# A change to a kernel

A Trainium2 kernel in raw Bass. Each change is traced through the code before it is run; then its result is given, and at the end why.

## The inputs

From the reference program:

~~~python
kernel_name = 'mk_vit_tower_d2_tok_img256_r4_a0c09e'
~~~

The reference program's inputs, by name, type and shape:

~~~text
x: float32 [8, 3, 128, 128]
L0_tok_Wp: float32 [768, 64]
L0_tok_bp: float32 [64]
L0_tok_W1: float32 [2, 64]
L0_tok_b1: float32 [64]
L0_tok_W2: float32 [64, 64]
L0_tok_b2: float32 [64]
L0_attn_Wq: float32 [512, 64]
L0_attn_Wk: float32 [64, 64]
L0_attn_Wv: float32 [64, 64]
L0_attn_Wo: float32 [64, 512]
L0_ffn_attention_mask: float32 [8, 1, 1, 1024]
L0_ffn_wr: float32 [64, 1]
L0_ffn_br: float32 [1]
L0_ffn_w1: float32 [64, 256]
L0_ffn_b1: float32 [256]
L0_ffn_w2: float32 [256, 64]
L0_ffn_b2: float32 [64]
L1_attn_edge_index: int32 [2, 16384]
L1_attn_edge_attr: float32 [16384, 3]
L1_attn_Wq: float32 [64, 64]
L1_attn_bq: float32 [64]
L1_attn_Wk: float32 [64, 64]
L1_attn_bk: float32 [64]
L1_attn_Wv: float32 [64, 64]
L1_attn_bv: float32 [64]
L1_attn_Wo: float32 [64, 64]
L1_attn_bo: float32 [64]
L1_attn_We: float32 [3, 8]
L1_attn_be: float32 [8]
L1_ffn_router_w: float32 [8, 64]
L1_ffn_w1: float32 [8, 64, 64]
L1_ffn_b1: float32 [8, 64]
L1_ffn_w2: float32 [8, 64, 64]
L1_ffn_b2: float32 [8, 64]
~~~

## The kernel

This version passes the check below. Parts that the changes do not touch are left out, as marked.

~~~python
import numpy as np
import concourse.bass as bass
from concourse import mybir
from contextlib import ExitStack
P = 128
BATCH, CH, SIDE, PATCH = 8, 3, 128, 16
NP = SIDE // PATCH
TOK = NP * NP
D = 64
HEADS = 8
HD = D // HEADS
EXPERTS = 8
# ... lines 13 to 16 left out
FIELDS = {
    "wp": [("Wp", P, KX * D)],
    "pos": [("posW2", D + 2, D), ("posW1", 3, D), ("grid", 3, P)],
    "ident": [("ident", P, P)],
    "attn0": [("Wq0", P, 4 * D), ("Wk0", P, D), ("WoT", P, 4 * D), ("col_idx", P, 1), ("row_pow", P, 2)],
    "both": [("WvT", D, 2 * D), ("w1f", D, HID), ("wr", D, 1), ("Wq1", D, 2 * P), ("Wk1", D, 2 * P), ("Wv1", D, D)],
    "mid": [("w2f", P, HID // P * D), ("b2f", 1, D), ("ones_row", 1, P), ("br", P, 1),
# ... lines 24 to 33 stand in the diff
    fp32 = mybir.dt.float32
    bf16 = mybir.dt.bfloat16
    i32 = mybir.dt.int32
    u32 = mybir.dt.uint32
    ALU = mybir.AluOpType
    ACT = mybir.ActivationFunctionType
    X = mybir.AxisListType.X
    NT = BATCH * TOK
    SLOTS = NT // P
    HALF = NT // 2
    EDGES = I["L1_attn_edge_index"].shape[1]
    ROWE = EDGES // P
    KSEL = max(1, TOK // 2) - 1
    EPS = 1e-5
# ... lines 48 to 51 left out
    with ctx:
        def sb(name, shape, dt=fp32):
            return ctx.enter_context(nc.sbuf_tensor(name, shape, dt))
        def sem(name):
            return ctx.enter_context(nc.semaphore(name))
        pack = {g: sb(f"pack_{g}", [P, width(g)]) for g in FIELDS}
        at = {}
        for g, fields in FIELDS.items():
            o = 0
            for name, parts, n in fields:
                at[name] = pack[g][0:P if g in TWICE else parts, o:o + n]
# ... lines 63 to 65 left out
        ident = at["ident"]
# ... lines 67 to 69 left out
        w1f, b2f, ones_row, wr, br, b1f = at["w1f"], at["b2f"], at["ones_row"], at["wr"], at["br"], at["b1f"]
        w2f = at["w2f"].rearrange("p (k d) -> p k d", d=D)
        eye2, earlier = at["eye2"], at["earlier"]
        WqP = at["Wq1"].rearrange("d (g n) -> d g n", g=2)
        WkP = at["Wk1"].rearrange("d (g n) -> d g n", g=2)
        Wv1, Wo1, bv_rep, bo_rep, WeB, bq1, bk1 = (at[n] for n in ("Wv1", "Wo1", "bv_rep", "bo_rep", "We", "bq1", "bk1"))
        rwT, b2e, b1e = at["rwT"], at["b2e"], at["b1e"]
        w1e = at["w1e"].rearrange("d (e f) -> d e f", f=D)
        w2e = at["w2e"].rearrange("p (q d) -> p q d", d=D)
# ... lines 79 to 85 stand in the diff
        ident_h = sb("ident_h", [P, P], bf16)
        ones_h = sb("ones_h", [P, D], bf16)
        mean64 = sb("mean64", [P, P])
        centre = sb("centre", [P, P])
        swap = sb("swap", [P, P])
# ... lines 91 to 93 left out
        ids = sb("ids", [P, ROWE], i32)
# ... lines 95 to 99 left out
        edge = sb("edge", [TOK, 4])
        edge_u = sb("edge_u", [TOK, 1], u32)
        attr = sb("attr", [TOK, 4])
        attrT = sb("attrT", [4, TOK])
        biasP = sb("biasP", [TOK, 2, P])
# ... lines 105 to 116 stand in the diff
        q0 = sb("q0", [P, 2, 4, HALF])
# ... lines 118 to 133 stand in the diff
        WoS = sb("WoS", [P, SLOTS, HEADS, D])
        hid = sb("hid", [P, 2, NT])
        wdiag = sb("wdiag", [P, 4, TOK])
        wcol = sb("wcol", [P, 4])
        gap = sb("gap", [P, 4, TOK])
        gate_bar = sb("gate_bar", [P, TOK])
        qT1 = sb("qT1", [P, 2, NT])
        kT1 = sb("kT1", [P, 2, NT])
        vB = sb("vB", [P, BATCH, 4, 2 * (HD + 1)])
        top1 = sb("top1", [P, SLOTS, HEADS])
        E1 = sb("E1", [P, SLOTS, HEADS, TOK])
        ET = sb("ET", [P, SLOTS, 4, P])
        rden = sb("rden", [P, SLOTS, HEADS])
        ctxn = sb("ctxn", [P, SLOTS, D])
        ctxT = sb("ctxT", [D, NT])
# ... lines 149 to 159 stand in the diff
        comb3 = sb("comb3", [P, SLOTS, 3, EXPERTS], bf16)
        comb3T = sb("comb3T", [3 * EXPERTS, NT], bf16)
        ge = sb("ge", [P, 4, NT])
# ... lines 163 to 174 stand in the diff
        s_key, s_keyT = sem("key_ready"), sem("keyT_ps")
        s_edge, s_attrT, s_attrT_ev = sem("edge_ready"), sem("attrT_ps"), sem("attrT_ready")
        s_eb, s_biasP, s_kb, s_kb_ev = sem("edgebias_ps"), sem("biasP_ready"), sem("kbias_ps"), sem("kbias_ready")
        s_emb = sem("emb_ps")
        s_h, s_hc, s_sq, s_var, s_lv, s_rs, s_x = (sem("h_ready"), sem("centred_ps"), sem("square_ready"), sem("variance_ps"),
                                                   sem("log_ready"), sem("scale_ready"), sem("x_ready"))
        s_xs, s_xs_ev = sem("swapped_ps"), sem("swapped_ready")
        s_q0, s_q0_a, s_q0_v, s_v0, s_v0_ev = (sem("q0_ps"), sem("q0_ready_act"), sem("q0_ready_dve"), sem("v0_ps"),
                                               sem("v0_ready"))
        s_sc0, s_mx0, s_sub0, s_exp0 = sem("scores0_ps"), sem("max0_done"), sem("shifted0_ps"), sem("exp0_done")
        s_shift, s_wosa, s_gbar = sem("shift_ready"), sem("wos2_ready"), sem("gate_bar_ready")
        s_sum0, s_rinv, s_wos, s_wosd = sem("sum0_done"), sem("rinv_ready"), sem("wos_ready"), sem("wos3_ready")
        s_m0, s_m0_ev, s_o0 = sem("mix0_ps"), sem("mix0_ready"), sem("attn0_ps")
# ... lines 188 to 204 stand in the diff
        block = ctx.enter_context(nc.Block())
        def bc(ap, axis, n):
            u = ap.unsqueeze(axis)
            shape = list(u.shape)
            shape[axis] = n
            return u.broadcast_to(shape)
        @block.sync
        def _(sp):
            def load(dst, src, s):
                sp.dma_start(dst, src).then_inc(s, 16)
            load(pack["wp"][:, :], packs["wp"], in_wp)
            load(Xt[:, :, 0:2, :], packs["x"][:, :, 0:2, :], in_x[0])
            load(Xt[:, :, 4:6, :], packs["x"][:, :, 4:6, :], in_x[2])
            sp.wait_ge(in_wp, 16)
            load(pack["attn0"][:, :], packs["attn0"], in_attn0)
# ... lines 220 to 230 stand in the diff
        def _(pool):
            gp = nc.gpsimd
            gp.iota(iota16[:, :, :], [[1, 16], [0, P]], base=0, channel_multiplier=0,
                    allow_small_or_imprecise_dtypes=True).then_inc(const_edge, 1)
            gp.memset(mean64[:, :], 0.0).then_inc(s_blk, 1)
            pool.wait_ge(s_blk, 1)
            for c in range(2):
                half = slice(c * D, (c + 1) * D)
# ... lines 239 to 245 stand in the diff
            pool.wait_ge(in_attn0, 16)
            gp.tensor_copy(row_pow[:, :], row_pow_f).then_inc(const_edge, 1)
            gp.tensor_copy(ident_h[:, :], ident).then_inc(const_moe, 1)
            gp.memset(ones_h[:, :], 1.0).then_inc(const_l1, 1)
            gp.memset(biasP[:, :, :], 0.0).then_inc(const_l1, 1)
            gp.memset(attr[:, :], 1.0).then_inc(const_l1, 1)
            gp.memset(vB[:, :, :, :], 0.0).then_inc(const_l1, 1)
            pool.wait_ge(const_l1, 4)
            for u in range(2):
                gp.memset(vB[u * TOK:(u + 1) * TOK, :, :, u * (HD + 1) + HD:u * (HD + 1) + HD + 1], 1.0).then_inc(const_l1, 1)
                pool.wait_ge(const_l1, 5 + u)
            def scaled_Wo(s):
                pool.wait_ge(s_rinv, s + 1)
                for u in {2: (0,), 3: (1,)}.get(s, (0, 1)):
                    gp.tensor_tensor(WoS[:, s, 4 * u:4 * u + 4, :].rearrange("p (b n) d -> p b n d", b=2),
                                     bc(WoT[:, 2 * u:2 * u + 2, :], 1, 2),
                                     bc(top0[:, 2, s, 4 * u:4 * u + 4].rearrange("p (b n) -> p b n", b=2), 3, D),
                                     ALU.mult).then_inc(s_wos, 1)
# ... lines 264 to 268 left out
            gp.indirect_dma_start(out=attr[:, 0:3], out_offset=None, in_=I["L1_attn_edge_attr"],
                                  in_offset=bass.IndirectOffsetOnAxis(ap=edge_u[:, 0:1], axis=0)).then_inc(in_attr, 16)
            pool.wait_ge(in_mid, 16)
            gp.tensor_scalar(gate_bar[:, :], earlier, -2e-38, None, ALU.mult).then_inc(s_gbar, 1)
            pool.wait_ge(s_h, 2)
            pool.wait_ge(s_x, 2)
# ... lines 275 to 292 stand in the diff
            act.dma_start(ids[:, :], I["L1_attn_edge_index"][1, :].rearrange("(p e) -> p e", p=P)).then_inc(in_ids, 16)
            act.dma_start(pack["pos"][0:D + 2, :], packs["pos"][0:D + 2, :]).then_inc(in_pos, 16)
            act.dma_start(Xt[:, :, 2:4, :], packs["x"][:, :, 2:4, :]).then_inc(in_x[1], 16)
# ... lines 296 to 302 stand in the diff
                act.wait_ge(s_var, k + 1)
                sc.activation(lv[k][:, :], V[:, 0:HALF], ACT.Ln, bias=eps[:, 0:1]).then_inc(s_lv, 1)
                act.wait_ge(s_lv, k + 1)
                sc.activation(rs[k][:, :], lv[k][:, :], ACT.Exp, scale=-0.5).then_inc(s_rs, 1)
            act.wait_ge(s_posh, 1)
            sc.activation(posh[0:D, :], B[4][0:D, 0:P], ACT.Relu).then_inc(s_posh_ev, 1)
            act.wait_ge(s_emb, 1)
            sc.activation(hT[0][:, :], B[0][:, 0:HALF], ACT.Copy).then_inc(s_h, 1)
            deviation(0)
            for u in range(2):
                act.wait_ge(s_q0, 2 * u + 1)
                sc.activation(q0[:, 0, 2 * u:2 * u + 2, :], B[4 + u][:, :].rearrange("p (q t) -> p q t", q=2),
                              ACT.Copy).then_inc(s_q0_a, 1)
            act.wait_ge(s_v0, 1)
            sc.activation(v0[:, :, :], psum[:, 2:4, 0:HALF], ACT.Copy).then_inc(s_v0_ev, 1)
            def mixed(s):
                act.wait_ge(s_m0, s + 1)
                sc.activation(M0[:, s, :], B[2 * s][:, 0:D], ACT.Copy).then_inc(s_m0_ev, 1)
            act.wait_ge(s_shift, 1)
            for i in range(HEADS):
                ins = sc.activation(E0[:, 0, i, :], B[i // 4][:, i % 4 * TOK:(i % 4 + 1) * TOK], ACT.Exp,
                                    bias=shift[:, i:i + 1], scale=SC0)
            ins.then_inc(s_exp0, 1)
            for s in range(1, SLOTS):
                act.wait_ge(s_sub0, s)
                sc.activation(E0[:, s, :, :].rearrange("p (m q) t -> p m (q t)", m=2), psum[:, 2 * s:2 * s + 2, 0:HALF],
# ... lines 329 to 331 left out
            for i in range(4, HEADS):
                ins = sc.activation(WoS[:, 2, i, :], WoT[:, 2 + i % 2, :], ACT.Copy, scale=top0[:, 2, 2, i:i + 1])
# ... lines 334 to 337 left out
            act.wait_ge(in_mid, 16)
            sc.activation(bq_scaled[:, :], bq1, ACT.Copy, scale=SC0).then_inc(s_bq, 1)
            deviation(1)
            sc.preload_act_table(ACT.Gelu_apprx_tanh)
            for k in range(2):
                act.wait_ge(s_hid, k + 1)
                sc.activation(hid[:, k, :].rearrange("p (c t) -> p c t", c=2), psum[:, 2 * k:2 * k + 2, 0:HALF],
                              ACT.Gelu_apprx_tanh, bias=b1f[:, k:k + 1]).then_inc(s_gelu, 1)
            sc.preload_act_table_set("natural_log_exp_and_others")
            deviation(2)
            act.wait_ge(s_bq, 1)
            for c in range(2):
                act.wait_ge(s_q1, c + 1)
                for g in range(2):
                    sc.activation(qT1[:, g, c * HALF:(c + 1) * HALF], B[4 + 2 * c][:, g * HALF:(g + 1) * HALF],
                                  ACT.Identity, bias=bq_scaled[:, g:g + 1], scale=SC0).then_inc(s_q1_ev, 1)
            def exp1(s):
                act.wait_ge(s_sub1, s + 1)
                sc.activation(E1[:, s, :, :], E1[:, s, :, :], ACT.Exp).then_inc(s_exp1, 1)
            def et_copy(s):
                act.wait_ge(s_et, s + 1)
                bank = B[(2, 3, 6, 2)[s]]
                sc.activation(ET[:, s, :, :].rearrange("p q n -> p (q n)"), bank[:, :], ACT.Copy).then_inc(s_et_ev_a, 1)
            exp1(0)
            exp1(1)
            et_copy(0)
            et_copy(1)
# ... lines 365 to 390 stand in the diff
            step = [0]
            def link(ins):
                step[0] += 1
                ins.then_inc(s_vec, 1)
                dve.wait_ge(s_vec, step[0])
            ve.memset(warm[:, :], 0.0).then_inc(s_warm, 1)
            ve.memset(posh[D:D + 2, :], 1.0).then_inc(s_warm, 1)
            dve.wait_ge(in_ids, 16)
            link(ve.tensor_scalar(idf[:, 0, :], ids[:, :], 0.0, float(TOK), ALU.is_lt, ALU.mult))
            link(ve.tensor_tensor(idf[:, 1, :], ids[:, :], idf[:, 0, :], ALU.add))
            link(ve.tensor_scalar(idf[:, 2, :], idf[:, 1, :], float(TOK), -1.0, ALU.min, ALU.max))
            for k in range(4):
                ins = ve.tensor_scalar(idb[:, k, :], idf[:, 2, :], float(-16 * k), None, ALU.add)
            link(ins)
            dve.wait_ge(const_edge, 1)
            def hot(k):
                ve.tensor_tensor(onehot[:, 16 * k:16 * k + 16, :], bc(idb[:, k, :], 1, 16), iota16[:, :, :],
                                 ALU.is_equal).then_inc(s_hot, 1)
            hot(0)
            dve.wait_ge(in_ident, 16)
            dve.wait_ge(s_blk, 3)
            ve.tensor_tensor(centre[:, :], ident, mean64[:, :], ALU.subtract).then_inc(s_centre, 1)
            hot(1)
# ... lines 414 to 420 stand in the diff
            dve.wait_ge(s_g, 1)
            ve.tensor_copy(G[:, 0:HEADS:2, :], B[6][:, 0:256].rearrange("p (q c) -> p q c", c=D)).then_inc(s_g_ev, 1)
            ve.tensor_copy(G[:, 1:HEADS:2, :], B[5][:, 0:256].rearrange("p (q c) -> p q c", c=D)).then_inc(s_g_ev, 1)
            normal(0)
            dve.wait_ge(s_expo, 4)
# ... lines 426 to 432 left out
            def softmax0_max(s):
                S = psum[:, 2 * s:2 * s + 2, 0:HALF].rearrange("p m (q t) -> p m q t", t=TOK)
                dve.wait_ge(s_sc0, s + 1)
                ve.tensor_reduce(top0[:, 0, s, :].rearrange("p (m q) -> p m q", m=2), S, X, ALU.max,
                                 negate=True).then_inc(s_mx0, 1)
            def softmax0_sum(s):
                dve.wait_ge(s_exp0, s + 1)
                ve.tensor_reduce(top0[:, 1, s, :], E0[:, s, :, :], X, ALU.add).then_inc(s_sum0, 1)
# ... lines 441 to 444 left out
            ve.tensor_scalar(shift[:, :], top0[:, 0, 0, :], SC0, None, ALU.mult).then_inc(s_shift, 1)
# ... lines 446 to 450 left out
            dve.wait_ge(in_attn0, 16)
            link(ve.tensor_scalar(last[:, 0, :], expo[:, :, 1], 0.0, 128.0, ALU.is_gt, ALU.mult))
            link(ve.tensor_tensor(last[:, 1, :], last[:, 0, :], expo[:, :, 1], ALU.add))
            link(ve.tensor_tensor(last[:, 2, :], last[:, 1, :], expo[:, :, 0], ALU.max))
            ve.tensor_scalar(last[:, 0, :], last[:, 2, :], float(D), col_idx, ALU.mult, ALU.add).then_inc(s_key, 1)
# ... lines 456 to 458 left out
            link(ve.tensor_reduce(edge[:, 0:1], B[3][0:TOK, 0:P], X, ALU.max))
            link(ve.tensor_scalar(edge[:, 1:2], edge[:, 0:1], float(ABSENT), None, ALU.is_ge))
            link(ve.tensor_scalar(edge_u[:, 0:1], edge[:, 0:1], float(-ABSENT), 0.0, ALU.add, ALU.max))
# ... lines 462 to 464 left out
            ve.tensor_tensor(WoS[:, 3, 0:4, :].rearrange("p (b n) d -> p b n d", b=2),
                             bc(WoT[:, 0:2, :], 1, 2),
                             bc(top0[:, 2, 3, 0:4].rearrange("p (b n) -> p b n", b=2), 3, D),
                             ALU.mult).then_inc(s_wosd, 1)
            dve.wait_ge(s_h, 1)
            dve.wait_ge(s_o0, 4)
            for b in range(2):
# ... lines 472 to 477 stand in the diff
            link(ve.tensor_scalar(wB[:, :, :].rearrange("p b n -> p (b n)"), B[4][:, 0:HALF], br, None, ALU.add))
            link(ve.tensor_tensor(wdiag[:, :, :], wB[:, :, :], bc(eye2, 1, 4), ALU.mult))
            link(ve.tensor_reduce(wcol[:, :], wdiag[:, :, :], X, ALU.add))
            link(ve.tensor_tensor(gap[:, :, :], wB[:, :, :], bc(wcol[:, :], 2, TOK), ALU.subtract))
            dve.wait_ge(s_gbar, 1)
            ve.tensor_tensor(ahead_h[:, :, :], gap[:, :, :], bc(gate_bar[:, :], 1, 4), ALU.is_gt).then_inc(s_cmp, 1)
# ... lines 484 to 486 left out
            ve.scalar_tensor_tensor(gateB[:, :], B[5][:, 0:HALF], float(TOK - 1 - KSEL), wB[:, :, :].rearrange("p b n -> p (b n)"),
                                    ALU.is_gt, ALU.mult).then_inc(s_gate, 1)
            dve.wait_ge(s_gate, 1)
            dve.wait_ge(s_y, 1)
            ve.tensor_tensor(yG[:, :], B[6][:, 0:HALF], gateB[:, :], ALU.mult).then_inc(s_yg, 1)
            dve.wait_ge(s_eb, 1)
            dve.wait_ge(const_l1, 2)
            ve.tensor_scalar(biasP[:, :, :].rearrange("j g (h k) -> j g h k", h=4)[:, :, :, HD:HD + 1].rearrange("j g h k -> j g (h k)"),
                             B[7][0:TOK, D:D + HEADS].rearrange("j (g h) -> j g h", g=2), edge[:, 1:2], None, ALU.mult).then_inc(s_biasP, 1)
            normal(2)
            dve.wait_ge(s_kb, 1)
            for g in range(2):
                ins = ve.tensor_scalar(kbias[:, g, :], B[7][:, g * TOK:(g + 1) * TOK], bk1[:, g:g + 1],
                                       None, ALU.add)
            ins.then_inc(s_kb_ev, 1)
            dve.wait_ge(s_kb_ev, 1)
            for c in range(2):
                dve.wait_ge(s_k1, c + 1)
                for g in range(2):
                    ve.tensor_tensor(kT1[:, g, c * HALF:(c + 1) * HALF].rearrange("p (b n) -> p b n", n=TOK),
                                     B[5 + 2 * c][:, g * HALF:(g + 1) * HALF].rearrange("p (b n) -> p b n", n=TOK),
                                     bc(kbias[:, g, :], 1, 4), ALU.add).then_inc(s_k1_ev, 1)
            dve.wait_ge(const_l1, 6)
            def softmax1_shift(s):
                c, j = s // 2, s % 2
                S = psum[:, 4 * c:4 * c + 4, j * P:(j + 1) * P].rearrange("p q (g t) -> p q g t", t=TOK)
                top = top1[:, s, :].rearrange("p (q g) -> p q g", g=2)
                dve.wait_ge(s_sc1, c + 1)
                ve.tensor_reduce(top, S, X, ALU.max).then_inc(s_mx1, 1)
                dve.wait_ge(s_mx1, s + 1)
                ve.tensor_tensor(E1[:, s, :, :].rearrange("p (q g) t -> p q g t", g=2), S, bc(top, 3, TOK),
                                 ALU.subtract).then_inc(s_sub1, 1)
            for s in range(SLOTS):
                softmax1_shift(s)
            dve.wait_ge(s_v1, 2)
            for u in range(2):
                half = slice(u * TOK, (u + 1) * TOK)
                ins = ve.tensor_tensor(vB[half, :, :, u * (HD + 1):u * (HD + 1) + HD].rearrange("p (c b) q k -> p c b q k", c=2),
                                       psum[half, 0:2, 0:HALF].rearrange("p c (b q k) -> p c b q k", b=4, k=HD)[:, :, :, 4 * u:4 * u + 4, :],
                                       bc(bc(bv_rep[half, :].rearrange("p (q k) -> p q k", k=HD)[:, 4 * u:4 * u + 4, :], 1, 4), 1, 2),
                                       ALU.add)
            ins.then_inc(s_v1_ev, 1)
            dve.wait_ge(s_et, 4)
            ve.tensor_copy(ET[:, 3, :, :].rearrange("p q n -> p (q n)"), B[2][:, :]).then_inc(s_et_ev_v, 1)
            for c in range(2):
                sl = slice(2 * c, 2 * c + 2)
                C = (B[4], B[5])[c][:, 0:2 * HEADS * (HD + 1)].rearrange("p (s q k) -> p s q k", s=2, k=HD + 1)
                dve.wait_ge(s_av, c + 1)
                link(ve.reciprocal(rden[:, sl, :], C[:, :, :, HD]))
                for g in range(2):
# ... lines 537 to 578 stand in the diff
            link(ve.tensor_reduce(esum[:, :], esel[:, :, :], X, ALU.add))
            ve.scalar_tensor_tensor(lgd[:, :, :], lg[:, :, :], 2.0, bc(esum[:, :], 2, EXPERTS), ALU.mult,
                                    ALU.subtract).then_inc(s_lgd, 1)
            link(ve.tensor_scalar(mhalf[:, :, :].rearrange("p s e -> p (s e)"), erank[:, :], 2.0, 0.5, ALU.is_lt, ALU.mult))
            dve.wait_ge(s_lgt, 1)
            ve.scalar_tensor_tensor(comb[:, :, :], lgt[:, :, :], 1.0, mhalf[:, :, :], ALU.add, ALU.mult).then_inc(s_comb, 1)
            ve.scalar_tensor_tensor(comb3[:, :, 0, :], lgt[:, :, :], 1.0, mhalf[:, :, :], ALU.add, ALU.mult).then_inc(s_comb, 1)
            dve.wait_ge(s_comb, 2)
            link(ve.tensor_tensor(comb3[:, :, 1, :], comb[:, :, :], comb3[:, :, 0, :], ALU.subtract))
            link(ve.tensor_tensor(part[:, :, :], comb3[:, :, 0, :], comb3[:, :, 1, :], ALU.add))
            ve.tensor_tensor(comb3[:, :, 2, :], comb[:, :, :], part[:, :, :], ALU.subtract).then_inc(s_comb, 1)
            dve.wait_ge(s_c3, 1)
            ve.tensor_copy(comb3T[:, :], C3[:, :]).then_inc(s_c3_ev, 1)
# ... lines 592 to 600 stand in the diff
            rows = [slice(c * D, (c + 1) * D) for c in range(2)]
            def tr(o, i, n):
                return nc.tensor.transpose(o, i, ident[0:n, 0:n])
            def keep_clock(bank, n):
                for _ in range(n):
                    mm(B[bank][:, :], lhsT=warm[:, 0:P], rhs=warm[:, :], start=True, stop=True)
            pe.wait_ge(s_warm, 1)
            keep_clock(1, WARM)
            pe.wait_ge(in_wp, 16)
            def embed(i):
                pe.wait_ge(in_x[i], 16)
                for q in range(2 * i, 2 * i + 2):
                    for c in range(2):
                        mm(B[0][rows[c], 0:HALF], lhsT=Wp[:, q, :], rhs=Xt[:, c, q, :], start=(q == 0), stop=False)
            pe.wait_ge(in_pos, 16)
# ... lines 616 to 619 left out
            pe.wait_ge(s_warm, 2)
            for c in range(2):
                mm(B[0][rows[c], 0:HALF], lhsT=posW2, rhs=bc(posh[:, :], 1, 2), start=False, stop=False)
            pe.wait_ge(in_x[2], 16)
            for q in range(4, KX):
                for c in range(2):
                    ins = mm(B[0][rows[c], 0:HALF], lhsT=Wp[:, q, :], rhs=Xt[:, c, q, :], start=False, stop=(q == KX - 1))
            ins.then_inc(s_emb, 1)
            def last_rows(k):
                pe.wait_ge(s_hot, k + 1)
                pe.wait_ge(const_edge, 2)
# ... lines 631 to 633 left out
            pe.wait_ge(in_attn0, 16)
# ... lines 635 to 641 left out
            mm(B[1][:, 0:HALF], lhsT=centre[:, :], rhs=hT[0][:, :], start=True, stop=True).then_inc(s_hc, 1)
            last_rows(0)
            pe.wait_ge(s_sq, 1)
            mm(B[2][:, 0:HALF], lhsT=mean64[:, :], rhs=sq[0][:, :], start=True, stop=True).then_inc(s_var, 1)
# ... lines 646 to 648 left out
            pe.wait_ge(s_x, 1)
            mm(B[1][:, 0:HALF], lhsT=swap[:, :], rhs=xC[0][:, :], start=True, stop=True).then_inc(s_xs, 1)
# ... lines 651 to 659 left out
            pe.wait_ge(in_both, 32)
# ... lines 661 to 726 left out
            tr(B[3][0:TOK, 0:P], last[:, 0, :], P).then_inc(s_keyT, 1)
# ... lines 728 to 738 left out
            mm(B[7][:, 0:HALF], lhsT=centre[:, :], rhs=hT[1][:, :], start=True, stop=True).then_inc(s_hc, 1)
            keep_clock(2, 2)
            pe.wait_ge(s_sq, 2)
            mm(B[0][:, 0:HALF], lhsT=mean64[:, :], rhs=sq[1][:, :], start=True, stop=True).then_inc(s_var, 1)
            pe.wait_ge(in_mid, 16)
# ... lines 744 to 747 left out
            pe.wait_ge(s_x, 2)
# ... lines 749 to 758 left out
            pe.wait_ge(const_l1, 3)
            tr(B[7][0:4, 0:TOK], attr[:, :], TOK).then_inc(s_attrT, 1)
# ... lines 761 to 767 left out
            pe.wait_ge(const_l1, 1)
# ... lines 769 to 778 left out
            mm(B[0][:, 0:HALF], lhsT=centre[:, :], rhs=yG[:, :], start=False, stop=True).then_inc(s_hc, 1)
# ... lines 780 to 784 left out
            pe.wait_ge(s_sq, 3)
            mm(B[1][:, 0:HALF], lhsT=mean64[:, :], rhs=sq[2][:, :], start=True, stop=True).then_inc(s_var, 1)
            keep_clock(4, 5)
            pe.wait_ge(s_x, 3)
# ... lines 789 to 810 left out
            def values1(c):
                pe.wait_ge(s_sub1, 2)
                for b in range(4):
                    for u in range(2):
                        ins = mm(B[c][rows[u], b * D:(b + 1) * D], lhsT=xC[2][rows[c], b * TOK:(b + 1) * TOK],
                                 rhs=Wv1[rows[c], :], start=True, stop=True)
                ins.then_inc(s_v1, 1)
            def probsT(s):
                pe.wait_ge(s_exp1, s + 1)
                bank = B[(2, 3, 6, 2)[s]]
                for q in range(4):
                    ins = tr(bank[:, q * P:(q + 1) * P], E1[:, s, 2 * q:2 * q + 2, :], P)
# ... lines 823 to 838 left out
            keep_clock(4, 8)
# ... lines 840 to 845 left out
            keep_clock(7, 4)
            probsT(2)
            pe.wait_ge(s_v1_ev, 1)
            context(0)
            keep_clock(7, 3)
# ... lines 851 to 922 stand in the diff
    import concourse.bacc as _bacc
    from concourse import mybir as _mybir
    from concourse.bass_utils import run_bass_kernel_spmd as _run
    nc = _bacc.Bacc("TRN2", target_bir_lowering=False, num_devices=1)
    I = {name: _np.asarray(value) for name, value in inputs.items()}
# ... lines 928 to 944 left out
    e8 = _np.arange(EXPERTS)
    sel3 = _np.zeros((3 * EXPERTS, EXPERTS, D), f4)
    sel3[_np.arange(3 * EXPERTS), _np.tile(e8, 3)] = 1
    wo = I["L0_attn_Wo"].reshape(D, TOK, 2, 2, 2)
    fields = {
# ... lines 950 to 953 left out
        "ident": _np.eye(P, dtype=f4),
# ... lines 955 to 990 left out
        for name, rows, cols in parts:
# ... lines 992 to 997 left out
    packs = {}
    for name in list(arrays):
        a = arrays.pop(name)
        arrays[f"in_{name}_dram"] = a
        packs[name] = nc.dram_tensor(f"in_{name}_dram", a.shape, _mybir.dt.from_np(a.dtype), kind="ExternalInput").ap()
# ... lines 1003 to 1014 left out
~~~

## The check

Each version is built for the chip and then run in the instruction-level simulator with its race detector on. The run must end, and the outputs must be finite and agree with the reference within bounds. A version can fail by a data race, a semaphore race, a deadlock, NaN or inf, wrong values, a read of memory that it has not written, or a refusal by the build. The simulator fills memory that was never written with NaN and refuses most reads of bytes that still belong to an earlier tile. The race detector takes semaphore waits and drains, with what follows from them, as order. Queue order serves between TensorE's matmuls and transposes, except in the row-tile case below; on another engine it does not order a compute instruction's write after an earlier compute instruction's read, whatever the distance. It also counts as data races, when nothing orders them, two engines on one PSUM bank and 32-partition quadrant, reads included; two matmuls from different row tiles of one tiling mode into one bank and quadrant; and two Pool instructions in which different Q7 cores both read or both write the same 16 partitions, the cores being counted from each operand's start partition. A wait on an engine's compute instruction covers its earlier compute instructions. Most reads of SBUF or PSUM bytes last written under another tensor's name are refused, padding included.

## Change 1, to the kernel above

~~~diff
--- before.py
+++ after.py
@@ -24,10 +24,11 @@
             ("b1f", P, HID // P), ("eye2", P, TOK), ("earlier", P, TOK),
             ("Wo1", D, D), ("bv_rep", P, D), ("bo_rep", P, D), ("We", 4, HEADS),
             ("bq1", P, 2), ("bk1", P, 2)],
-    "moe": [("rwT", D, EXPERTS), ("w1e", D, EXPERTS * D), ("w2e", P, EXPERTS // 2 * D), ("b2e", EXPERTS, D),
+    "expert": [("rwT", D, EXPERTS), ("w1e", D, EXPERTS * D)],
+    "moe": [("w2e", P, EXPERTS // 2 * D), ("b2e", EXPERTS, D),
             ("b1e", P, EXPERTS // 2), ("earlier8", P, EXPERTS * EXPERTS), ("sel3", 3 * EXPERTS, EXPERTS * D)],
 }
-TWICE = ("both",)
+TWICE = ("both", "expert")
 def width(group):
     return sum(n for _, _, n in FIELDS[group])
 def vit_tower(nc, I, packs, out):
@@ -79,7 +80,6 @@
         earlier8 = at["earlier8"].rearrange("p (e f) -> p e f", e=EXPERTS)
         Xt = sb("Xt", [P, 2, KX, HALF])
         warm = sb("warm", [P, 512], bf16)
-        neg_half = sb("neg_half", [P, SLOTS])
         iota16 = sb("iota16", [P, 16, P], bf16)
         row_pow = sb("row_pow", [P, 2], bf16)
         sel3 = sb("sel3", [3 * EXPERTS, 4, P], bf16)
@@ -105,12 +105,16 @@
         kbias = sb("kbias", [P, 2, TOK])
         posh = sb("posh", [D + 2, P])
         hT = [sb(f"hT{i}", [P, HALF]) for i in range(3)]
-        sq = [sb(f"sq{i}", [P, HALF]) for i in range(3)]
-        lv = [sb(f"lv{i}", [P, HALF]) for i in range(3)]
-        rs = [sb(f"rs{i}", [P, HALF]) for i in range(3)]
-        xC = [sb(f"xC{i}", [P, HALF]) for i in range(3)]
+        sq = [sb(f"sq{i}", [P, HALF]) for i in range(4)]
+        lv = [sb(f"lv{i}", [P, HALF]) for i in range(4)]
+        rs = [sb(f"rs{i}", [P, HALF]) for i in range(4)]
+        xC = [sb(f"xC{i}", [P, HALF]) for i in range(4)]
         xS = sb("xS", [P, HALF])
         resT = sb("resT", [P, HALF])
+        resT3 = sb("resT3", [P, HALF])
+        row_sum = sb("row_sum", [D, 2])
+        Wo1c = sb("Wo1c", [D, D])
+        bo1c = sb("bo1c", [1, D])
         wB = sb("wB", [P, 4, TOK])
         gateB = sb("gateB", [P, HALF])
         yG = sb("yG", [P, HALF])
@@ -118,16 +122,7 @@
         v0 = sb("v0", [P, 2, HALF])
         M0 = sb("M0", [P, SLOTS, D])
         ahead_h = sb("ahead_h", [P, 4, TOK], bf16)
-        h3 = sb("h3", [P, SLOTS, D])
         h4 = sb("h4", [P, SLOTS, D])
-        stats = sb("stats", [P, SLOTS, 6])
-        mv = sb("mv", [P, SLOTS, 2])
-        var = sb("var", [P, SLOTS])
-        rstd = sb("rstd", [P, SLOTS])
-        xn = sb("xn", [P, SLOTS, D])
-        xT = sb("xT", [D, NT])
-        res2 = sb("res2", [P, SLOTS, D])
-        res3 = sb("res3", [P, SLOTS, D])
         top0 = sb("top0", [P, 3, SLOTS, HEADS])
         shift = sb("shift", [P, HEADS])
         E0 = sb("E0", [P, SLOTS, HEADS, TOK])
@@ -149,11 +144,12 @@
         lg = sb("lg", [P, SLOTS, EXPERTS])
         lgd = sb("lgd", [P, SLOTS, EXPERTS])
         lgt = sb("lgt", [P, SLOTS, EXPERTS])
-        better = sb("better", [P, 3, SLOTS * EXPERTS, EXPERTS])
+        better = sb("better", [P, 2, SLOTS * EXPERTS, EXPERTS])
         erank = sb("erank", [P, SLOTS * EXPERTS])
         esel = sb("esel", [P, SLOTS, EXPERTS])
         esum = sb("esum", [P, SLOTS])
         mhalf = sb("mhalf", [P, SLOTS, EXPERTS])
+        bar = sb("bar", [P, EXPERTS, EXPERTS])
         comb = sb("comb", [P, SLOTS, EXPERTS])
         combT = sb("combT", [EXPERTS, NT])
         part = sb("part", [P, SLOTS, EXPERTS])
@@ -163,12 +159,11 @@
         gs = sb("gs", [P, 4, NT])
         psum = ctx.enter_context(nc.psum_tensor("psum", [P, 8, 512], fp32))
         B = [psum[:, i, :] for i in range(8)]
-        in_ids, in_wp, in_pos, in_ident, in_attn0, in_both, in_mid, in_moe = (
-            sem(f"in_{n}") for n in ("ids", "wp", "pos", "ident", "attn0", "both", "mid", "moe"))
+        in_ids, in_wp, in_pos, in_ident, in_attn0, in_both, in_mid, in_expert, in_moe = (
+            sem(f"in_{n}") for n in ("ids", "wp", "pos", "ident", "attn0", "both", "mid", "expert", "moe"))
         in_x = [sem(f"in_x{i}") for i in range(3)]
         in_attr, out_done = sem("in_attr"), sem("out_done")
-        s_warm, const_half, const_edge, const_l1, const_moe = (sem(n) for n in
-                                                               ("warm_ready", "const_half", "const_edge", "const_l1", "const_moe"))
+        s_warm, const_edge, const_l1, const_moe = (sem(n) for n in ("warm_ready", "const_edge", "const_l1", "const_moe"))
         s_blk, s_centre, s_swap = sem("mean64_ready"), sem("centre_ready"), sem("swap_ready")
         s_posh, s_posh_ev, s_g, s_g_ev, s_bq = sem("posh_ps"), sem("posh_ready"), sem("g_ps"), sem("g_ready"), sem("bq_scaled")
         s_hot, s_expo, s_expo_ev = sem("onehot_ready"), sem("expo_ps"), sem("expo_read")
@@ -188,17 +183,16 @@
         s_wr, s_hid, s_gelu, s_y = sem("weights_ps"), sem("hid_ps"), sem("gelu_ready"), sem("ffn_ps")
         s_cmp, s_rank, s_gate, s_yg, s_res = (sem("ahead_ready"), sem("rank_ps"), sem("gate_ready"), sem("gated_ready"),
                                               sem("residual_ready"))
-        s_h2, s_hR = sem("h2_ready"), sem("h2_rows_ps")
+        s_h2, s_woc = sem("h2_ready"), sem("wo1_centred")
         s_vec = sem("vector_step")
         s_q1, s_q1_ev, s_k1, s_k1_ev = sem("q1_ps"), sem("q1_ready"), sem("k1_ps"), sem("k1_ready")
-        s_v1, s_v1_ev, s_h2b = sem("v1_ps"), sem("v1_ready"), sem("h2_bias_ready")
+        s_v1, s_v1_ev = sem("v1_ps"), sem("v1_ready")
         s_sc1, s_mx1, s_sub1, s_exp1 = sem("scores1_ps"), sem("max1_done"), sem("shifted1"), sem("exp1_done")
         s_et, s_et_ev_a, s_et_ev_v, s_av = sem("ET_ps"), sem("ET_ready_act"), sem("ET_ready_dve"), sem("ctx_ps")
-        s_ctx, s_ctxT, s_ctxT_ev, s_o1 = sem("ctx_ready"), sem("ctxT_ps"), sem("ctxT_ready"), sem("attn1_ps")
-        s_h3, s_st, s_mv, s_v3, s_rstd = sem("h3_ready"), sem("stats_done"), sem("meanvar_done"), sem("var_ready"), sem("rstd_ready")
-        s_xn, s_xt, s_xt_ev, s_res3 = sem("xn_ready"), sem("xT_ps"), sem("xT_ready"), sem("res3_ready")
+        s_ctx, s_ctxT, s_ctxT_ev, s_res3 = sem("ctx_ready"), sem("ctxT_ps"), sem("ctxT_ready"), sem("residual3_ready")
         s_lg, s_lgd, s_lgt, s_comb = sem("logits_ps"), sem("logit_gap"), sem("logit_tanh"), sem("comb_ready")
         s_eh, s_eg, s_cr, s_gs = sem("expert_hid_ps"), sem("expert_gelu"), sem("comb_rep_ps"), sem("expert_scaled")
+        s_bar = sem("bar_ready")
         s_ct, s_ct_ev, s_fin, s_out_v, s_out_a = sem("combT_ps"), sem("combT_ready"), sem("moe_ps"), sem("out_dve"), sem("out_act")
         s_c3, s_c3_ev = sem("comb3T_ps"), sem("comb3T_ready")
         C3 = B[3][0:3 * EXPERTS, 0:NT // 2].bitcast(bf16)
@@ -220,11 +214,13 @@
             for c in range(2):
                 load(pack["both"][c * D:(c + 1) * D, :], packs["both"][0:D, :], in_both)
             load(pack["mid"][:, :], packs["mid"], in_mid)
+            for c in range(2):
+                load(pack["expert"][c * D:(c + 1) * D, :], packs["expert"][0:D, :], in_expert)
             load(pack["moe"][:, :], packs["moe"], in_moe)
             out_v = out.rearrange("(c s b) t d -> c (b t) s d", c=2, s=2)
+            sp.wait_ge(s_out_a, 1)
+            sp.dma_start(out_v[0], h4[:, 0:2, :]).then_inc(out_done, 16)
             sp.wait_ge(s_out_v, 1)
-            sp.dma_start(out_v[0], h4[:, 0:2, :]).then_inc(out_done, 16)
-            sp.wait_ge(s_out_a, 1)
             sp.dma_start(out_v[1], h4[:, 2:4, :]).then_inc(out_done, 16)
             sp.wait_ge(out_done, 32)
         @block.gpsimd
@@ -239,7 +235,6 @@
                 gp.memset(mean64[half, half], 1.0 / D).then_inc(s_blk, 1)
                 pool.wait_ge(s_blk, c + 2)
             gp.memset(eps[:, :], EPS).then_inc(s_blk, 1)
-            gp.memset(neg_half[:, :], -0.5).then_inc(const_half, 1)
             pool.wait_ge(in_ident, 16)
             for c in range(2):
                 gp.tensor_copy(swap[:, c * D:(c + 1) * D], ident[:, (1 - c) * D:(2 - c) * D]).then_inc(s_swap, 1)
@@ -275,18 +270,13 @@
             gp.tensor_tensor(resT[:, :], hT[1][:, :], xC[1][:, :], ALU.add).then_inc(s_res, 1)
             pool.wait_ge(in_moe, 16)
             gp.tensor_copy(sel3[:, :, :].rearrange("k q m -> k (q m)"), at["sel3"]).then_inc(const_moe, 1)
+            gp.tensor_scalar(bar[:, :, :], earlier8, -2e-38, None, ALU.mult).then_inc(s_bar, 1)
             pool.wait_ge(s_yg, 1)
             pool.wait_ge(s_res, 1)
             gp.tensor_tensor(hT[2][:, :], resT[:, :], yG[:, :], ALU.add).then_inc(s_h2, 1)
-            pool.wait_ge(const_half, 1)
-            for c in range(2):
-                pool.wait_ge(s_v3, c + 1)
-                gp.tensor_tensor(rstd[:, 2 * c:2 * c + 2], var[:, 2 * c:2 * c + 2], neg_half[:, 0:2],
-                                 ALU.pow).then_inc(s_rstd, 1)
-            for c in range(2):
-                pool.wait_ge(s_xn, c + 1)
-                sl = slice(2 * c, 2 * c + 2)
-                gp.tensor_tensor(res3[:, sl, :], h3[:, sl, :], xn[:, sl, :], ALU.add).then_inc(s_res3, 1)
+            pool.wait_ge(s_x, 4)
+            pool.wait_ge(s_h2, 1)
+            gp.tensor_tensor(resT3[:, :], hT[2][:, :], xC[3][:, :], ALU.add).then_inc(s_res3, 1)
         @block.scalar
         def _(act):
             sc = nc.scalar
@@ -296,7 +286,7 @@
             act.dma_start(pack["ident"][:, :], packs["ident"]).then_inc(in_ident, 16)
             sc.preload_act_table_set("natural_log_exp_and_others")
             def deviation(k):
-                HC, V = ((B[1], B[2]), (B[7], B[0]), (B[0], B[1]))[k]
+                HC, V = ((B[1], B[2]), (B[7], B[0]), (B[0], B[1]), (B[6], B[1]))[k]
                 act.wait_ge(s_hc, k + 1)
                 sc.activation(sq[k][:, :], HC[:, 0:HALF], ACT.Square).then_inc(s_sq, 1)
                 act.wait_ge(s_blk, 4)
@@ -365,26 +355,25 @@
             exp1(2)
             exp1(3)
             et_copy(2)
-            sc.preload_act_table(ACT.Gelu)
             for c in range(2):
                 act.wait_ge(s_ctxT, c + 1)
                 bank = (B[7], B[0])[c]
                 sc.activation(ctxT[:, c * HALF:(c + 1) * HALF], bank[0:D, 0:HALF], ACT.Copy).then_inc(s_ctxT_ev, 1)
-            for c in range(2):
-                act.wait_ge(s_xt, c + 1)
-                sc.activation(xT[:, c * HALF:(c + 1) * HALF], B[c][0:D, 0:HALF], ACT.Copy).then_inc(s_xt_ev, 1)
+            deviation(3)
+            sc.preload_act_table(ACT.Gelu)
             act.wait_ge(in_moe, 16)
             for q in range(4):
                 if q == 2:
                     act.wait_ge(s_lgd, 1)
                     sc.activation(lgt[:, :, :], lgd[:, :, :], ACT.Tanh, scale=0.5).then_inc(s_lgt, 1)
-                act.wait_ge(s_eh, q + 1)
-                sc.activation(ge[:, q, :], B[4 + q][:, :], ACT.Gelu, bias=b1e[:, q:q + 1]).then_inc(s_eg, 1)
+                act.wait_ge(s_eh, q // 2 + 1)
+                first, at_ = 4 + q // 2 * 2, q % 2 * HALF
+                sc.activation(ge[:, q, :].rearrange("p (c t) -> p c t", c=2), psum[:, first:first + 2, at_:at_ + HALF],
+                              ACT.Gelu, bias=b1e[:, q:q + 1]).then_inc(s_eg, 1)
             act.wait_ge(s_ct, 1)
-            sc.activation(combT[:, :], B[4][0:EXPERTS, :], ACT.Copy).then_inc(s_ct_ev, 1)
+            sc.activation(combT[:, :], B[1][0:EXPERTS, :], ACT.Copy).then_inc(s_ct_ev, 1)
             act.wait_ge(s_fin, 1)
-            act.wait_ge(s_out_v, 1)
-            sc.activation(h4[:, 2:4, :].rearrange("p s d -> p (s d)"), B[5][:, P:2 * P], ACT.Copy).then_inc(s_out_a, 1)
+            sc.activation(h4[:, 0:2, :].rearrange("p s d -> p (s d)"), B[4][:, 0:P], ACT.Copy).then_inc(s_out_a, 1)
         @block.vector
         def _(dve):
             ve = nc.vector
@@ -414,7 +403,7 @@
             hot(2)
             hot(3)
             def normal(k):
-                HC = (B[1], B[7], B[0])[k]
+                HC = (B[1], B[7], B[0], B[6])[k]
                 dve.wait_ge(s_hc, k + 1)
                 dve.wait_ge(s_rs, k + 1)
                 ve.tensor_tensor(xC[k][:, :], HC[:, 0:HALF], rs[k][:, :], ALU.mult).then_inc(s_x, 1)
@@ -472,6 +461,13 @@
                 old, new = (h.rearrange("p (j b n) -> p j b n", j=2, n=TOK)[:, :, b, :] for h in (hT[0], hT[1]))
                 ins = ve.tensor_tensor(new, old, B[1 + 4 * b][:, 0:P].rearrange("p (j n) -> p j n", j=2), ALU.add)
             ins.then_inc(s_h, 1)
+            dve.wait_ge(in_mid, 16)
+            ve.tensor_reduce(row_sum[:, 0:1], Wo1, X, ALU.add).then_inc(s_woc, 1)
+            ve.tensor_reduce(row_sum[0:1, 1:2], bo_rep[0:1, :], X, ALU.add).then_inc(s_woc, 1)
+            dve.wait_ge(s_woc, 2)
+            ve.scalar_tensor_tensor(Wo1c[:, :], row_sum[:, 0:1].broadcast_to([D, D]), -1.0 / D, Wo1, ALU.mult, ALU.add).then_inc(s_woc, 1)
+            ve.scalar_tensor_tensor(bo1c[:, :], row_sum[0:1, 1:2].broadcast_to([1, D]), -1.0 / D, bo_rep[0:1, :], ALU.mult,
+                                    ALU.add).then_inc(s_woc, 1)
             normal(1)
             dve.wait_ge(s_wr, 1)
             dve.wait_ge(in_mid, 16)
@@ -537,42 +533,17 @@
                     ins = ve.tensor_tensor(ctxn[:, sl, 32 * g:32 * g + 32].rearrange("p s (q k) -> p s q k", k=HD),
                                            C[:, :, g:HEADS:2, 0:HD], bc(rden[:, sl, g:HEADS:2], 3, HD), ALU.mult)
                 ins.then_inc(s_ctx, 1)
-            dve.wait_ge(s_hR, 1)
-            ve.tensor_tensor(res2[:, :, :].rearrange("p (c j) d -> p c j d", c=2),
-                             B[6][:, 0:HALF].rearrange("p (j c d) -> p c j d", j=2, c=2),
-                             bc(bc(bo_rep, 1, 2), 1, 2), ALU.add).then_inc(s_h2b, 1)
-            def ln_norm(c):
-                dve.wait_ge(s_rstd, c + 1)
-                for s in (2 * c, 2 * c + 1):
-                    ins = ve.tensor_scalar(xn[:, s, :], h3[:, s, :], mv[:, s, 0:1], rstd[:, s:s + 1], ALU.subtract, ALU.mult)
-                ins.then_inc(s_xn, 1)
-            for c in range(2):
-                sl = slice(2 * c, 2 * c + 2)
-                dve.wait_ge(s_o1, c + 1)
-                dve.wait_ge(s_h2b, 1)
-                ve.tensor_tensor(h3[:, sl, :], res2[:, sl, :], (B[1], B[2])[c][:, 0:P].rearrange("p (s d) -> p s d", s=2),
-                                 ALU.add).then_inc(s_h3, 1)
-                dve.wait_ge(s_h3, c + 1)
-                for s in (2 * c, 2 * c + 1):
-                    ve.bn_stats(stats[:, s, :], h3[:, s, :]).then_inc(s_st, 1)
-                for s in (2 * c, 2 * c + 1):
-                    dve.wait_ge(s_st, s + 1)
-                    ve.bn_aggr(mv[:, s, :], stats[:, s, :]).then_inc(s_mv, 1)
-                dve.wait_ge(s_mv, 2 * c + 2)
-                ve.tensor_scalar(var[:, 2 * c:2 * c + 2], mv[:, 2 * c:2 * c + 2, 1], EPS, None, ALU.add).then_inc(s_v3, 1)
-            ln_norm(0)
-            ln_norm(1)
+            normal(3)
             dve.wait_ge(s_lg, 1)
-            link(ve.tensor_copy(lg[:, :, :].rearrange("p s e -> p (s e)"), B[3][:, 0:SLOTS * EXPERTS]))
+            link(ve.tensor_copy(lg[:, :, :].rearrange("p (c j) e -> p c (j e)", c=2), psum[:, 2:4, 0:2 * EXPERTS]))
             dve.wait_ge(in_moe, 16)
             other = bc(lg[:, :, :], 2, EXPERTS)
             own = bc(lg[:, :, :], 3, EXPERTS)
-            bt = [better[:, n, :, :].rearrange("p (s e) f -> p s e f", e=EXPERTS) for n in range(3)]
-            link(ve.tensor_tensor(bt[0], other, own, ALU.is_equal))
-            link(ve.tensor_tensor(bt[1], bt[0], bc(earlier8, 1, SLOTS), ALU.mult))
-            link(ve.tensor_tensor(bt[2], other, own, ALU.is_gt))
-            link(ve.tensor_tensor(bt[0], bt[1], bt[2], ALU.add))
-            link(ve.tensor_reduce(erank[:, :], better[:, 0, :, :], X, ALU.add))
+            bt = [better[:, n, :, :].rearrange("p (s e) f -> p s e f", e=EXPERTS) for n in range(2)]
+            link(ve.tensor_tensor(bt[0], other, own, ALU.subtract))
+            dve.wait_ge(s_bar, 1)
+            link(ve.tensor_tensor(bt[1], bt[0], bc(bar[:, :, :], 1, SLOTS), ALU.is_gt))
+            link(ve.tensor_reduce(erank[:, :], better[:, 1, :, :], X, ALU.add))
             lgs = lg[:, :, :].rearrange("p s e -> p (s e)")
             sel = esel[:, :, :].rearrange("p s e -> p (s e)")
             link(ve.scalar_tensor_tensor(sel, erank[:, :], 2.0, lgs, ALU.is_lt, ALU.mult))
@@ -592,9 +563,11 @@
             for q in range(4):
                 dve.wait_ge(s_eg, q + 1)
                 dve.wait_ge(s_cr, q + 1)
-                ve.tensor_tensor(gs[:, q, :], ge[:, q, :], (B[2], B[1], B[0], B[3])[q][:, :], ALU.mult).then_inc(s_gs, 1)
-            dve.wait_ge(s_fin, 1)
-            ve.tensor_copy(h4[:, 0:2, :].rearrange("p s d -> p (s d)"), B[5][:, 0:P]).then_inc(s_out_v, 1)
+                for half in (slice(0, NT),) if q < 3 else (slice(0, HALF), slice(HALF, NT)):
+                    ve.tensor_tensor(gs[:, q, half], ge[:, q, half], (B[2], B[0], B[1], B[3])[q][:, half],
+                                     ALU.mult).then_inc(s_gs, 1)
+            dve.wait_ge(s_fin, 2)
+            ve.tensor_copy(h4[:, 2:4, :].rearrange("p s d -> p (s d)"), B[5][:, 0:P]).then_inc(s_out_v, 1)
         @block.tensor
         def _(pe):
             mm = nc.tensor.matmul
@@ -851,72 +824,81 @@
             probsT(3)
             context(1)
             pe.wait_ge(s_h2, 1)
-            for j in range(2):
-                ins = tr(B[6][:, j * P:(j + 1) * P], hT[2][:, j * P:(j + 1) * P], P)
-            ins.then_inc(s_hR, 1)
-            keep_clock(3, 5)
+            pe.wait_ge(s_woc, 4)
+            mm(B[6][:, 0:HALF], lhsT=centre[:, :], rhs=hT[2][:, :], start=True, stop=False, skip_group_check=True)
+            for c in range(2):
+                mm(B[6][rows[c], 0:HALF], lhsT=bo1c[:, :], rhs=bc(ones_row, 1, 2), start=False, stop=False, skip_group_check=True)
+            keep_clock(3, 4)
             for c in range(2):
                 pe.wait_ge(s_ctx, c + 1)
                 for j in range(2):
                     ins = tr((B[7], B[0])[c][0:D, j * P:(j + 1) * P], ctxn[:, 2 * c + j, :], P)
                 ins.then_inc(s_ctxT, 1)
+            keep_clock(3, 1)
             for c in range(2):
                 pe.wait_ge(s_ctxT_ev, c + 1)
-                for j in range(2):
-                    s = 2 * c + j
-                    ins = mm((B[1], B[2])[c][:, j * D:(j + 1) * D], lhsT=ctxT[:, s * P:(s + 1) * P], rhs=Wo1,
-                             start=True, stop=True)
-                ins.then_inc(s_o1, 1)
-            pe.wait_ge(s_ctxT_ev, 2)
-            keep_clock(0, 11)
-            for c in range(2):
-                pe.wait_ge(s_xn, c + 1)
-                for j in range(2):
-                    ins = tr(B[c][0:D, j * P:(j + 1) * P], xn[:, 2 * c + j, :], P)
-                ins.then_inc(s_xt, 1)
-                if c == 0:
-                    pe.wait_ge(s_h3, 1)
-                    keep_clock(1, 3)
-            pe.wait_ge(s_h3, 2)
-            keep_clock(2, 3)
-            pe.wait_ge(in_moe, 16)
-            pe.wait_ge(s_xt_ev, 2)
+                ins = mm(B[6][rows[c], 0:HALF], lhsT=Wo1c[:, :], rhs=ctxT[:, c * HALF:(c + 1) * HALF], start=False, stop=True,
+                         skip_group_check=True)
+            ins.then_inc(s_hc, 1)
+            keep_clock(3, 2)
+            pe.wait_ge(s_sq, 4)
+            mm(B[1][:, 0:HALF], lhsT=mean64[:, :], rhs=sq[3][:, :], start=True, stop=True).then_inc(s_var, 1)
+            keep_clock(2, 5)
+            pe.wait_ge(in_expert, 32)
+            pe.wait_ge(s_x, 4)
             for s in range(SLOTS):
-                ins = mm(B[3][:, s * EXPERTS:(s + 1) * EXPERTS], lhsT=xT[:, s * P:(s + 1) * P], rhs=rwT,
+                c, j = s // 2, s % 2
+                ins = mm(B[2 + c][:, j * EXPERTS:(j + 1) * EXPERTS], lhsT=xC[3][rows[c], j * P:(j + 1) * P], rhs=rwT[rows[c], :],
                          start=True, stop=True)
             ins.then_inc(s_lg, 1)
-            keep_clock(2, 2)
             for q in range(4):
-                mm(B[4 + q][:, :], lhsT=w1e[:, 2 * q:2 * q + 2, :], rhs=xT[:, :], start=True, stop=True).then_inc(s_eh, 1)
+                for c in range(2):
+                    ins = mm(B[4 + q // 2 * 2 + c][:, q % 2 * HALF:(q % 2 + 1) * HALF], lhsT=w1e[rows[c], 2 * q:2 * q + 2, :],
+                             rhs=xC[3][rows[c], :], start=True, stop=True)
+                if q % 2 == 1:
+                    ins.then_inc(s_eh, 1)
+            F = (B[4], B[5])
             pe.wait_ge(s_eg, 2)
-            pe.wait_ge(s_res3, 2)
-            F = B[5]
-            mm(F[:, 0:256], lhsT=ident, rhs=res3[:, :, :].rearrange("p s d -> p (s d)"), start=True, stop=True)
+            for c in range(2):
+                for j in range(2):
+                    mm(F[c][:, j * D:(j + 1) * D], lhsT=ctxT[:, (2 * c + j) * P:(2 * c + j + 1) * P], rhs=Wo1, start=(j == 0), stop=False,
+                       skip_group_check=True)
+                mm(F[c][:, 0:P], lhsT=ones_row, rhs=bc(bo_rep[0:1, :], 1, 2), start=False, stop=False, skip_group_check=True)
+            pe.wait_ge(s_res3, 1)
+            for j in range(2):
+                for c in range(2):
+                    mm(F[c][:, j * D:(j + 1) * D], lhsT=resT3[rows[c], j * P:(j + 1) * P], rhs=ident[rows[c], rows[c]], start=False,
+                       stop=False, skip_group_check=True)
             pe.wait_ge(s_comb, 1)
             for s in range(SLOTS):
-                ins = tr(B[4][0:EXPERTS, s * P:(s + 1) * P], comb[:, s, :], P)
+                ins = tr(B[1][0:EXPERTS, s * P:(s + 1) * P], comb[:, s, :], P)
             ins.then_inc(s_ct, 1)
-            keep_clock(2, 3)
             pe.wait_ge(s_comb, 3)
             pe.wait_ge(const_moe, 2)
             for s in range(SLOTS):
                 ins = nc.tensor.transpose(C3[:, s * P:(s + 1) * P], comb3[:, s, :, :], ident_h[:, :])
             ins.then_inc(s_c3, 1)
+            keep_clock(2, 2)
             pe.wait_ge(s_c3_ev, 1)
             for q in range(4):
-                mm((B[2], B[1], B[0], B[3])[q][:, :], lhsT=sel3[:, q, :], rhs=comb3T[:, :], start=True, stop=True).then_inc(s_cr, 1)
-            pe.wait_ge(s_eg, 3)
-            keep_clock(6, 4)
-            pe.wait_ge(s_ct_ev, 1)
+                if q == 2:
+                    pe.wait_ge(s_ct_ev, 1)
+                mm((B[2], B[0], B[1], B[3])[q][:, :], lhsT=sel3[:, q, :], rhs=comb3T[:, :], start=True, stop=True).then_inc(s_cr, 1)
+            pe.wait_ge(s_eg, 4)
+            keep_clock(7, 3)
             for s in range(SLOTS):
-                mm(F[:, s * D:(s + 1) * D], lhsT=combT[:, s * P:(s + 1) * P], rhs=b2e, start=False, stop=False,
+                mm(F[s // 2][:, s % 2 * D:(s % 2 + 1) * D], lhsT=combT[:, s * P:(s + 1) * P], rhs=b2e, start=False, stop=False,
                    skip_group_check=True)
             for q in range(4):
-                pe.wait_ge(s_gs, q + 1)
                 for s in range(SLOTS):
-                    ins = mm(F[:, s * D:(s + 1) * D], lhsT=gs[:, q, s * P:(s + 1) * P], rhs=w2e[:, q, :], start=False,
-                             stop=(q == 3), skip_group_check=True)
-            ins.then_inc(s_fin, 1)
+                    if q < 3:
+                        pe.wait_ge(s_gs, q + 1)
+                    else:
+                        pe.wait_ge(s_gs, 4 + s // 2)
+                    ins = mm(F[s // 2][:, s % 2 * D:(s % 2 + 1) * D], lhsT=gs[:, q, s * P:(s + 1) * P], rhs=w2e[:, q, :],
+                             start=False, stop=(q == 3), skip_group_check=True)
+                    if q == 3 and s % 2 == 1:
+                        ins.then_inc(s_fin, 1)
 _OUTS = [((8, 64, 64), 'float32')]
 def kernel(**inputs):
     import numpy as _np
~~~

### Trace

1. The hunks in order.
- FIELDS: `rwT` and `w1e` move from "moe" to a new group "expert", which joins `TWICE`.
- Tensors: `neg_half`, `h3`, `stats`, `mv`, `var`, `rstd`, `xn`, `xT`, `res2` and `res3` go. `sq`, `lv`, `rs` and `xC` gain a fourth entry. `resT3`, `row_sum`, `Wo1c`, `bo1c` and `bar` are new, and `better` shrinks to two planes.
- Semaphores: `in_expert`, `s_woc` and `s_bar` are new. The LN chain's semaphores go.
- sync: two expert loads; the output stores follow `s_out_a`, then `s_out_v`.
- Pool: `bar` and `resT3` come in; the pow and `res3` go.
- ACT: `deviation(3)` on B[6]/B[1], gelu over two banks, `combT` from B[1], `h4[:, 0:2]` from B[4].
- DVE: centred Wo1 and bias, `normal(3)`, a new rank, `gs` q=3 in halves, `h4[:, 2:4]` from B[5].
- PE: B[6] accumulates centred h3; logits go to B[2]/B[3], expert hidden to B[4..7], F to B[4] and B[5].

2. Weights. The loads `load(pack["expert"][c * D:(c + 1) * D, :], ...)` fill partitions 0-63 and 64-127 and raise `in_expert` to 32. PE runs `pe.wait_ge(in_expert, 32)` before reading `rwT[rows[c], :]` and `w1e[rows[c], ...]`, so only the full count lets it through. The host packing is in left-out lines. PE's own `in_moe` wait is removed. Are `b2e` and `w2e` still covered? ACT's `act.wait_ge(in_moe, 16)` precedes every expert gelu, and PE waits `s_eg` 4 before `b2e` and `w2e`. Covered.

3. Space. Per partition, four new `HALF` tensors in the lists (4 KiB), `resT3` (1 KiB), `Wo1c`, `bo1c` and `bar` add about 5.8 KiB. Removing `h3`, `xn`, `res2`, `res3` (4 KiB), `xT` (2 KiB) and one `better` plane (1 KiB) exceeds that. No growth.

4. Centred weights. DVE waits `in_mid` 16, the two reduces take `s_woc` to 1 and 2, `dve.wait_ge(s_woc, 2)` orders the reads, and the two writes take it to 3 and 4. PE waits 4. Wo1 minus its row mean is the centring of ctx·Wo1 over d, and the bias likewise. All operands start at partition 0.

5. B[6]. `centre`·`hT[2]` with start=True clears all four quadrants. Then `bo1c` (K=1) goes to `rows[c]`, and `ctxT` (K=64, partitions 0-63) goes to `rows[c]`. Both halves of `ctxT` use row tile 0, so no two row tiles of one mode meet here. Only the last matmul increments `s_hc`, to 4, and it covers the earlier ones. The earlier reader of B[6] is `et_copy(2)`; its order before this write depends on `context(1)`, whose body is left out. The old transposes into B[6] stood at the same place.

6. Norm. ACT squares B[6], then PE waits `s_sq` 4 and writes B[1], whose earlier values were read before `s_v1_ev`. Ln waits `s_var` 4, Exp waits `s_lv` 4, and DVE waits `s_rs` 4 before reading B[6]. ACT's read of B[6] therefore precedes DVE's through PE and back. Ln and Exp run before `preload_act_table(ACT.Gelu)`, under the natural-log-exp set.

7. Logits and hidden. c=0 goes to B[2], c=1 to B[3], so the two 64-row tiles use separate banks. Hidden q=0,1 go to B[4], B[5] and q=2,3 to B[6], B[7], again one c per bank. `s_x` 4 shows DVE finished with B[4] and B[5] (context) and B[6]; `s_ctxT_ev` 2 frees B[7]. The lg copy reads [P,2,16] into slots s=2c+j, which agrees. Gelu q waits `s_eh` 1,1,2,2 and writes [P,2,256].

8. Rank. `bar` is -2e-38 where earlier and zero elsewhere; equal logits give 0 > -2e-38 only where earlier. DVE waits `s_bar` 1, and Pool waits `in_moe` before writing it. `better[:, 1]` is the plane reduced, and it is the one written last.

9. F. PE waits `s_eg` 2, so gelus 0 and 1 have left B[4] and B[5]. j=0 with start clears each bank's bits, j=1 finds clear bits and overwrites, and `ones_row`·`bo_rep` adds over columns 0-127. Question: in B[5], `ctxT` sits on rows 0-63 and `resT3[rows[1]]` on rows 64-127, both 64-row tiles, same quadrants. Does anything order them? `pe.wait_ge(s_res3, 1)` does not: Pool raises it from `s_x` 4 and `s_h2`, before these matmuls.

10. Between them stands `mm(F[c][:, 0:P], lhsT=ones_row, ...)`, K=1, a 32-row tile at row 0, into the same bank. It follows `ctxT` on an overlapping row tile, and `resT3` comes after it in another tiling mode. The stated collision concerns row tiles of one mode, as in the Trainium skill's PSUM page (different row tiles of one tiling mode collide). With queue order holding across the mode change, the chain `ctxT`, `ones_row`, `resT3` is ordered. Whether a mode change itself orders them is not said by the Trainium skill, so this stays the weak place. The sum would be right in either case in program order: h2 + xn + ctx·Wo1 + bo.

11. Tail banks. `combT` transposes go to B[1] after `s_comb` 1, long after Ln read it; q=2 replication rewrites B[1] after `s_ct_ev` 1. B[0] was freed by `s_ctxT_ev` 2, B[3] by `s_c3_ev`. `keep_clock(2, 2)` follows the lg read through `s_comb`, and `keep_clock(7, 3)` follows `s_eg` 4.

12. Deadlock by hand. ACT at q=2 waits `s_lgd`, which needs only logits and `bar`. `combT` copy waits `s_ct`, issued by PE after `s_comb` 1, which needs tanh only. PE at replication q=2 needs that copy, which follows gelu 3, which needs `s_eh` 2, already issued. No cycle.

13. Output. `s_gs` ends at 5: PE waits 1, 2, 3, then 4 for slots 0-1 and 5 for slots 2-3. `s_fin` becomes 1 at q=3, s=1, when B[4] is complete, and 2 at s=3 for B[5]. ACT reads B[4] while PE writes B[5], different banks. Each store waits for the engine that wrote its half of `h4`.

14. Weighing. Values, counts and remaining banks close. The riskiest access is `resT3[rows[1]]` into B[5] after `ctxT` on the other row tile; the `ones_row` matmul, of another tiling mode, is the line between them that closes it. The forecast is a pass, with a data race in B[5] as the main alternative.

Verdict before the run: it passes the check (chance of passing: 66 in 100).

### Result

The version failed with a data race.

~~~text
PsumBankConflict: PSUM bank conflict (core 0): PE WRITE(psum) and the earlier PE WRITE(psum) both use PSUM bank 5, partitions 0-31, and nothing orders them: the earlier instruction is PE instruction #459 and engine PE is only synchronized with PE instructions through #450. PSUM collision: two Tensor Engine matmuls from different row tiles (stationary operands at SBUF partitions 0 and 64, tiling mode 64x128) write the same PSUM bank quadrant (partitions 0-127 and 0-127) without ordering. The PE array runs different row tiles of one tiling mode concurrently; on trn2 this is NRT error 1004 (PSUM_COLLISION) at 4 or more fp32 columns per matmul and silently wrong sums at 1-2 columns.
Prior Instruction I-1021 :  PE Matmult out=[dt.float32@psum_set+2624:[[4096, 128], [1, 64]]] in=[dt.float32@pack_mid_set+451:[[655, 64], [1, 64]], dt.float32@ctxT_set+384:[[512, 64], [1, 128]]] start_tensor_calc=False stop_tensor_calc=False tile_size=(64, 128) tile_position=(0, 0) 
Current Instruction I-1025 :  PE Matmult out=[dt.float32@psum_set+2560:[[4096, 128], [1, 64]]] in=[dt.float32@pack_ident_set+8256:[[128, 64], [1, 64]], dt.float32@resT3_set+16384:[[256, 64], [1, 128]]] start_tensor_calc=False stop_tensor_calc=False tile_size=(64, 128) tile_position=(64, 0) 
~~~

## Trying a fix

Steps 9 and 10 named it: I-1021 is `ctxT` with j=1 into B[5] at row 0, I-1025 `resT3[rows[1]]` at row 64, both 64x128. The 32-row `ones_row` matmul between them orders nothing in this check; a PE semaphore raised there and waited for must.

~~~diff
--- before.py
+++ after.py
@@ -193,5 +193,5 @@
         s_lg, s_lgd, s_lgt, s_comb = sem("logits_ps"), sem("logit_gap"), sem("logit_tanh"), sem("comb_ready")
         s_eh, s_eg, s_cr, s_gs = sem("expert_hid_ps"), sem("expert_gelu"), sem("comb_rep_ps"), sem("expert_scaled")
-        s_bar = sem("bar_ready")
+        s_bar, s_base = sem("bar_ready"), sem("attn1_base_ps")
         s_ct, s_ct_ev, s_fin, s_out_v, s_out_a = sem("combT_ps"), sem("combT_ready"), sem("moe_ps"), sem("out_dve"), sem("out_act")
         s_c3, s_c3_ev = sem("comb3T_ps"), sem("comb3T_ready")
@@ -864,5 +864,7 @@
                     mm(F[c][:, j * D:(j + 1) * D], lhsT=ctxT[:, (2 * c + j) * P:(2 * c + j + 1) * P], rhs=Wo1, start=(j == 0), stop=False,
                        skip_group_check=True)
-                mm(F[c][:, 0:P], lhsT=ones_row, rhs=bc(bo_rep[0:1, :], 1, 2), start=False, stop=False, skip_group_check=True)
+                ins = mm(F[c][:, 0:P], lhsT=ones_row, rhs=bc(bo_rep[0:1, :], 1, 2), start=False, stop=False, skip_group_check=True)
+            ins.then_inc(s_base, 1)
+            pe.wait_ge(s_base, 1)
             pe.wait_ge(s_res3, 1)
             for j in range(2):
~~~

The last `ones_row` matmul raises `s_base` to 1 and covers both earlier `ctxT` matmuls, so PE's wait orders them before every `resT3` matmul. The increment precedes the wait, so no deadlock arises. Earlier hidden writes at row 64 are ordered through `s_eg` 2, and later F matmuls through `s_ct_ev`. One semaphore is added where several were removed. The remaining risk is values near a routing tie, or an access in left-out lines that the first error hid. Chance of passing: 87 in 100.

The patched version passed the check.

The patched version passed; it was not run on a chip. The pass confirms that a wait on `s_base` orders the two row tiles in B[5], and it cures the fault. The forecast's "both earlier `ctxT` matmuls" is loose in number: four precede it, two of them into B[5]. The wait also holds back the `c=0` `resT3` matmuls into B[4], which stay at row 0 and did not need it. The printed code shows no other place to mend.

## Why change 1 failed

The check's text decides the case: queue order serves between TensorE instructions, except across row tiles of one tiling mode that write one PSUM bank and quadrant. Before the change, F began with `lhsT=ident` over all 128 partitions, so within F no second 64-row tile wrote its bank. The Trainium skill's PSUM page gives error 1004 for such collisions at 4 or more columns; here there are 64. Whether this pair would overlap on a chip, with other matmuls between, remains unclear.

The trace in hindsight. Step 9 found the exact pair, and step 10 dismissed it: "With queue order holding across the mode change, the chain `ctxT`, `ones_row`, `resT3` is ordered." That premise was assumed. The check withholds queue order across row tiles of one tiling mode in one bank and quadrant, and takes semaphore waits and drains, with what follows from them, as order. A matmul of another mode in between is neither. Step 10 itself wrote that the point was not settled, yet step 14 named that line as the one "that closes it".

The code showed the answer: no PE wait between the two matmuls followed from the completion of the `ctxT` ones, and step 9 had already ruled out `s_res3`. Step 7 kept the row tiles of the logits and hidden layers in separate banks, the test that B[5] fails. The patched version passed with a wait as its only new order, so no second fault stood behind this one.

To carry over. When two matmuls from different row tiles of one tiling mode write one PSUM bank and quadrant, look for a wait or drain between them that follows from the earlier matmul's completion. An intervening matmul of another tiling mode did not count as order in this check.
